# A change to a kernel

A Trainium2 kernel in raw Bass. Each change is traced through the code before it is run; then its result is given, and at the end why.

## The inputs

From the reference program:

~~~python
kernel_name = 'mk_seq_postln_d1_jaxref_r4_8f460c'
~~~

The reference program's inputs, by name, type and shape:

~~~text
L0_attn_x: float32 [1, 4096, 256]
L0_attn_Wd_q_w: float32 [256, 128]
L0_attn_Wd_q_b: float32 [128]
L0_attn_Wu_q_w: float32 [128, 256]
L0_attn_Wu_q_b: float32 [256]
L0_attn_Wq_r_w: float32 [128, 256]
L0_attn_Wq_r_b: float32 [256]
L0_attn_Wk_r_w: float32 [256, 256]
L0_attn_Wk_r_b: float32 [256]
L0_attn_Wd_kv_w: float32 [256, 128]
L0_attn_Wd_kv_b: float32 [128]
L0_attn_Wu_k_w: float32 [128, 256]
L0_attn_Wu_k_b: float32 [256]
L0_attn_Wu_v_w: float32 [128, 256]
L0_attn_Wu_v_b: float32 [256]
L0_attn_Wo_w: float32 [256, 256]
L0_attn_Wo_b: float32 [256]
L0_ffn_weight_int8: int8 [256, 256]
L0_ffn_weight_scale: float32 [256, 1]
L0_ffn_bias: float32 [256]
~~~

## The kernel

This version passes the check below. Parts that the changes do not touch are left out, as marked.

~~~python
import numpy as np
import concourse.bass as bass
from concourse import mybir
from contextlib import ExitStack
S = 4096
D = 256
DQ = 128
H = 16
HD = D // H
EPS = 1e-5
SCALE = 1.0 / float(np.sqrt(np.float32(H + DQ + DQ)))
CH = 512
NCH = S // CH
HALF = S // 2
TH = HALF // 128
NT = 2 * H
PAIRS = NT // 2
KT = S // 128
QB = HALF // CH
BATCHES1 = ((TH, 22), (22, 28), (28, KT))
BATCHES2 = ((0, 12), (12, 22), (22, KT))
UPPER = KT // 2
BY_VECTOR = (15, 30, 31)
FIRST_BY_VECTOR = (15,)
SLOTS, SLOT = 3, 2
D_BANK, OT = 6, 7
RING = 24
def by_vector(t):
    return BY_VECTOR if t else FIRST_BY_VECTOR
def head_blocks(t):
    low, high = ([kt for kt in half if kt not in by_vector(t)] for half in (range(UPPER), range(UPPER, KT)))
    both = min(len(low), len(high))
    blocks = [b for n in range(both) for j in range(QB) for b in ((low[n], j), (high[n], j))]
    return blocks + [(kt, j) for kt in low[both:] + high[both:] for j in range(QB)]
HEAD_BLOCKS = [head_blocks(t) for t in range(NT)]
GROUPS = [(t, blocks[n:n + SLOT]) for t, blocks in enumerate(HEAD_BLOCKS) for n in range(0, len(blocks), SLOT)]
STEPS_ALL = len(GROUPS)
HEAD_STEP = [next(g for g, (of, _) in enumerate(GROUPS) if of == t) for t in range(NT)] + [STEPS_ALL]
TILES = [(t, kt) for t in range(NT) for kt in by_vector(t)]
CYCLES = len(TILES)
PLACE = {(t, kt, j): (g * SLOT + k) % RING for g, (t, blocks) in enumerate(GROUPS) for k, (kt, j) in enumerate(blocks)}
PERIOD = (HEAD_STEP[2] - HEAD_STEP[1]) / len(BY_VECTOR)
SPREAD, BLOCK_PHASE, VALUE_PHASE = 0.9, 1, 0
HEAD_GAP = 6
COPY_EARLY = 3
START = 0
def block_step(n):
    c, j = divmod(n, QB)
    s = START + int(c * PERIOD + j * PERIOD * SPREAD / QB)
    while s % SLOTS != BLOCK_PHASE:
        s += 1
    return s
BLOCK_STEP = [min(block_step(n), STEPS_ALL - 1) for n in range(QB * CYCLES)]
assert BLOCK_STEP == sorted(BLOCK_STEP)
def make_values():
    at = [[] for _ in range(STEPS_ALL + 1)]
    step = 0
    for t in range(NT):
        first = HEAD_STEP[t]
        ready = [(first + n // SLOT, kt) for n, (kt, j) in enumerate(HEAD_BLOCKS[t]) if j == QB - 1]
        for kt in by_vector(t):
            last = QB * TILES.index((t, kt)) + 2 * QB - 1
            done = BLOCK_STEP[last] + 5 if last < len(BLOCK_STEP) else STEPS_ALL
            ready.append((max(done, first + HEAD_GAP + 6), kt))
        step = max(step, first + HEAD_GAP)
        for g, kt in sorted(ready):
            step = max(step, g)
            while step < STEPS_ALL and (step % SLOTS != VALUE_PHASE or len(at[step]) == 2):
                step += 1
            at[min(step, STEPS_ALL)].append((t, kt))
        step += 1
    return at
VALUES = make_values()
VALUE_ORDER = [v for at in VALUES for v in at]
assert [t for t, _ in VALUE_ORDER] == [t for t in range(NT) for _ in range(KT)]
VALUE_COUNT = {v: n + 1 for n, v in enumerate(VALUE_ORDER)}
VALUES_END = [max(s for s, at in enumerate(VALUES) if any(of == t for of, _ in at)) for t in range(NT)]
def ring_need(g):
    before = g - RING // SLOT
    return max(VALUE_COUNT[GROUPS[before][0], kt] for kt, _ in GROUPS[before][1]) if before >= 0 else 0
VALUES_FIRST = [min(s for s, at in enumerate(VALUES) if any(of == t for of, _ in at)) for t in range(NT)]
COPY_AFTER = {max(n for n, s in enumerate(BLOCK_STEP) if s <= VALUES_FIRST[t + 1] - COPY_EARLY): t for t in range(NT - 1)}
assert len(COPY_AFTER) == NT - 1
HK = 3 * HD
PROJECT_CYCLE = next(c for c in range(CYCLES) if BLOCK_STEP[QB * c + QB - 1] >= HEAD_STEP[TH + 1])
PROJECT_STEP = {BLOCK_STEP[QB * (PROJECT_CYCLE + n) + QB - 1] + 4: n for n in range(TH)}
STATS_BLOCK = QB * (PROJECT_CYCLE + TH)
NORM_BLOCK = STATS_BLOCK + TH + 12
assert len(PROJECT_STEP) == TH and NORM_BLOCK + TH + 8 < QB * CYCLES
KR = 6 * HD
KM = KR + 3
K_SCALE = 2.0 ** 6
Q_SCALE = float(np.float32(SCALE / np.log(2.0) * 2.0 ** 8))
UNIT = 2.0 ** 14
EXP_SCALE = float(np.float32(np.log(2.0) / UNIT))
SHIFT_K = -(2.0 ** 7)
LOWEST = -126.0 * UNIT
TO_BITS = 2.0 ** 23 / UNIT
LEAD = 0.013534166053898067
POLY = [float(np.float32(c / LEAD)) for c in
        (0.50996422, 0.31201605, 0.16661336, -0.0021252)]
V_SCALE = float(np.float32(LEAD / 2))
THETA = (np.float32(10000.0) ** (np.float32(-2.0) * np.arange(D // 2, dtype=np.float32))
         / np.float32(D // 2)).astype(np.float32)
TURNED = 32
assert not THETA[TURNED // 2:].any()
FRACTION = 0.55
SUM_LOW = 2.0 ** -88
SUM_HIGH = 2.0 ** 90
SHIFT_MOST = 126.0 / (1.0 - FRACTION) * FRACTION * UNIT / -SHIFT_K
SQUARE_MOST = 6.0e4 ** 2
MAGIC = 1.5 * 2.0 ** 23
W_DQ, W_DKV, W_KR, W_UK, W_QR, W_UQ, W_UV, W_O, W_END = np.cumsum(
    [0, 2 * DQ, 2 * DQ, 2 * D, D, D, D, D, 2 * D]).tolist()
B_DQ, B_DKV, B_KR, B_UK, B_QR, B_UQ, B_UV, B_END = 0, 1, 2, 4, 6, 8, 10, 12
def build(nc, xT_d, x_d, w_d, bias_d, rows_d, tab_d, sel_d, ident_d, w8_d, out_d,
# ... lines 117 to 120 left out
    int32 = mybir.dt.int32
    ALU = mybir.AluOpType
    ACT = mybir.ActivationFunctionType
    AX = mybir.AxisListType.X
    ds = bass.ds
    ctx = ExitStack()
    with ctx:
        def sb(name, shape, dt):
            return ctx.enter_context(nc.sbuf_tensor(name, shape, dt))
        def sem(name):
            return ctx.enter_context(nc.semaphore(name))
        def dram(name, shape, dt):
            return nc.dram_tensor(name, shape, dt).ap()
# ... lines 134 to 171 left out
        pool_a = sb("parts_or_sums", [128, 4 * 3 * CH], fp32)
# ... lines 173 to 175 left out
        o_raw, turned, row_inv = (pool_a[:, n * CH:(n + 1) * CH] for n in range(3))
# ... lines 177 to 194 left out
        arena = sb("arena", [128, 30 * 1024], fp32)
        def cut(at, shape, dt=fp32):
            n = int(np.prod(shape)) // (2 if dt in (bf16, fp16) else 1)
            a = arena[:, at:at + n]
            if dt != fp32:
                a = a.bitcast(dt)
            if len(shape) == 2:
                a = a.rearrange("p (a b) -> p a b", b=shape[1])
            return a
        K1 = 1024
        C = {n: [cut((2 * m + p) * K1, (2, CH)) for p in range(2)] for m, n in enumerate("kq")}
        A = {n: [cut(4 * K1 + (2 * m + p) * CH, (CH,)) for p in range(2)] for m, n in enumerate("kq")}
        B = {n: [cut(6 * K1 + (2 * m + p) * CH, (CH,))[0:TURNED, :] for p in range(2)] for m, n in enumerate("kq")}
# ... lines 208 to 210 left out
        sq = {n: cut((13 + 4 * m) * K1, (2, S), bf16) for m, n in enumerate("kq")}
        shift_row = cut(21 * K1, (HALF,), fp16)[0:1, :]
        V = arena[:, 22 * K1:30 * K1].rearrange("p (h t r) -> p h t r", h=H, r=HD)
        P = arena[:, 0:RING * CH]
        bits = arena[:, 12 * K1:14 * K1]
        mantissa = arena[:, 14 * K1:16 * K1]
        power = arena[:, 16 * K1:18 * K1]
        poly = [arena[:, (18 + 2 * p) * K1:(20 + 2 * p) * K1] for p in range(2)]
        Y = cut(22 * K1, (KT, D))
# ... lines 220 to 222 left out
        Z = [ctkv[:, :].rearrange("p (t n) -> p t n", n=D), cut(4 * K1, (TH, D))]
# ... lines 224 to 229 left out
        def heads_out(half, k, at, n, rows=slice(0, 128)):
            if half == 0:
                return ctkv[rows, k * HALF + at:k * HALF + at + n]
            return (bits, mantissa)[k][rows, at:at + n]
        PS = ctx.enter_context(nc.psum_tensor("PS", [128, 8 * CH], fp32))
        def bank(b, n=1):
            return PS[:, b * CH:(b + n) * CH]
        s_w = sem("first_weights_in")
# ... lines 238 to 254 left out
        s_m = sem("shifts_out")
# ... lines 256 to 319 left out
        fast, full = Attention("a_"), Attention("f_")
        b_qk = sem("block_scores")
        b_bits = sem("block_bits")
# ... lines 323 to 325 left out
        p_proj = sem("first_tiles_projected")
        p_added = sem("first_residuals_added")
        p_rs = sem("first_inverse_deviations")
        PV0, QK0, NORM0 = 2 * KT, 2, 14
        NSTEP = 7
        EV0, ST0, RP0 = 8, 16, 12
        GRP = 8
        STEPS = 8
        ROPE = 6
        E0 = EV0 + GRP * NCH
        VALUE_BANKS = [4, 5, 6, 7, 4, 5, 6, 7, 0, 1, 2, 3, 4, 5, 6, 7]
        def load_stack(sp, s, t, par):
            h = t % H
            for half in range(2):
                low = 64 * half
                for at, first, n in ((0, 0, 2), (2, 0, 1)):
                    sp.dma_start(Kst[par][low + HD * at:low + HD * (at + n), :],
                                 k_rows[first:first + n, ds(h, 1), :, half * HALF:(half + 1) * HALF]
                                 .rearrange("a h r c -> (a h) r c")).then_inc(s, 16)
                for at, first, n in ((0, 0, 1), (1, 0, 2)):
                    sp.dma_start(Qst[par][low + HD * at:low + HD * (at + n), :],
                                 q_rows[first:first + n, ds(t, 1), :, :]
                                 .rearrange("a h r c -> (a h) r c")).then_inc(s, 16)
        def load_shift(sp, s, t, par):
            for half in range(2):
                sp.dma_start(Qst[par][64 * half + HK:64 * half + HK + 1, :], m_rows[ds(t, 1), :]).then_inc(s, 16)
        STACK_INC = 10 * 16
        NOT_FIRST = [kt for kt in BY_VECTOR if kt not in FIRST_BY_VECTOR]
        assert NOT_FIRST == list(range(KT - len(NOT_FIRST), KT))
        ONES_ALL = 3 + len(by_vector(0)) + len(by_vector(1)) + 1
        def load_values(sp, s, t, par):
            sp.dma_start(Vh[par][:, :, 0:HD],
                         v_dram[ds(t % H, 1), :, :].rearrange("a p (t r) -> (a p) t r", r=HD)).then_inc(s, 16)
        def load_thirds(sp, s, t):
            h = t % H
            def head_rows(src, at, first, n, copies):
                part = src[first:first + n, ds(at, 1), :, :].rearrange("a h r c -> (a h) r c")
                return part if n == copies else part.broadcast_to([copies, HD, part.shape[2]])
            first = 0
            for n in (3, 2, 1):
                sp.dma_start(K3[HD * first:HD * (first + n), :], head_rows(k3_rows, h, 0, n, n)).then_inc(s, 16)
                sp.dma_start(Q3[HD * first:HD * (first + n), :], head_rows(q3_rows, t, 3 - n, 1, n)).then_inc(s, 16)
                first += n
        def store_head(sp, a, t, count, par):
            sp.wait_ge(a.norm, NORM0 + NSTEP * count + 5)
            for j in range(QB):
                sp.dma_start(o_rows[ds(t, 1), :, j * CH:(j + 1) * CH].rearrange("a r c -> (a r) c"),
                             o_norm[par][32 * j:32 * j + HD, :]).then_inc(a.out[par], 16)
        def attention_sync(sp, a, first, end):
            for t in range(first, end):
                par = t % 2
                sp.wait_ge(a.qk, QK0 + HEAD_STEP[t + 1])
                load_stack(sp, a.stack[par], t + 2, par)
                load_shift(sp, a.stack[par], t + 2, par)
                store_head(sp, a, t, t, par)
                load_values(sp, a.vh[par], t + 2, par)
        def load_heads(sp, a, half, parts):
            for par in range(2):
                sp.wait_ge(a.out[par], 1 + 16 * QB * (PAIRS // 2 if half == 0 else PAIRS - 1))
            for k, rows in parts:
                sp.dma_start(heads_out(half, k, 0, HALF, rows),
                             o_dram[half, k * 128 + rows.start:k * 128 + rows.stop, :]).then_inc(a.heads[half], 16)
        EVERY, MOST = slice(0, 128), slice(0, 128 - 2 * HD)
        def last_heads(sp, a):
            for par in range(2):
                first = 128 - (2 - par) * HD
                sp.wait_ge(a.norm, NORM0 + NSTEP * (NT - 2 + par) + 5)
                for j in range(QB):
                    sp.dma_start(heads_out(1, 1, j * CH, CH, slice(first, first + HD)),
                                 o_norm[par][32 * j:32 * j + HD, :]).then_inc(a.last, 16)
        def attention_tensor(pe, a):
            def score_block(out, par, kt, j):
                low = 64 * (kt // UPPER)
                at = kt % UPPER * 128
                return nc.tensor.matmul(out, Kst[par][low:low + HK + 1, at:at + 128],
                                        Qst[par][low:low + HK + 1, j * CH:(j + 1) * CH], start=True, stop=True)
            def scores(g):
                t, blocks = GROUPS[g]
                if g == HEAD_STEP[t]:
                    pe.wait_ge(a.stack[t % 2], STACK_INC * (t // 2 + 1))
                for k, (kt, j) in enumerate(blocks):
                    last = score_block(bank(g % SLOTS * SLOT + k), t % 2, kt, j)
                last.then_inc(a.qk, 1)
            def block(n):
                c, j = divmod(n, QB)
                t, kt = TILES[c]
                if j == 0 and kt == by_vector(t)[0]:
                    pe.wait_ge(a.stack[t % 2], STACK_INC * (t // 2 + 1))
                if j == 0 and PROJECT_CYCLE < c <= PROJECT_CYCLE + TH:
                    pe.wait_ge(p_added, c - PROJECT_CYCLE)
                if n:
                    pe.wait_ge(b_bits, n)
                score_block(bank(D_BANK), t % 2, kt, j).then_inc(b_qk, 1)
            def values(t, kt):
                first, last_kt = VALUE_ORDER[KT * t][1], VALUE_ORDER[KT * t + KT - 1][1]
                if kt == first:
                    pe.wait_ge(a.vh[t % 2], 16 * (t // 2 + 1))
                    if t:
                        pe.wait_ge(a.norm, NORM0 + NSTEP * (t - 1) + 1)
                    if t == 2:
                        pe.wait_ge(s_ones, ONES_ALL)
                vector = kt in by_vector(t)
                if vector:
                    c = TILES.index((t, kt))
                    pe.wait_ge(b_exp, c + 1)
                for j in range(QB):
                    at = None if vector else PLACE[t, kt, j]
                    moving = poly[c % 2][:, j * CH:(j + 1) * CH] if vector else P[:, at * CH:(at + 1) * CH]
                    last = nc.tensor.matmul(PS[32 * j:32 * j + 32, OT * CH:(OT + 1) * CH],
                                            Vh[t % 2][:, kt, :], moving, start=kt == first, stop=kt == last_kt)
                last.then_inc(a.pv, 1)
            def project_first(n):
                if n == 0:
                    pe.wait_ge(a.heads[0], 16 * 2)
                    pe.wait_ge(a.yb, KT)
                pe.wait_ge(b_bits, QB * (PROJECT_CYCLE + n + 1))
                project_tile(n, PS[:, D_BANK * CH:D_BANK * CH + D]).then_inc(p_proj, 1)
            bias_out()
            for g in range(SLOTS):
                scores(g)
# ... lines 446 to 457 left out
        def bias_out():
            for k in range(2):
                last = nc.tensor.matmul(PS[:, OT * CH:OT * CH + D], bv_wide[:, k, :],
                                        w[:, W_O + k * D:W_O + (k + 1) * D], start=k == 0, stop=k == 1)
            last.then_inc(s_bo, 1)
        def project_tile(t, out, cs=(0, 1), starts=True, stops=True):
            for c in cs:
                last = nc.tensor.matmul(out, heads_out(t // TH, c, t % TH * 128, 128),
                                        w[:, W_O + c * D:W_O + (c + 1) * D], start=c == 0 and starts, stop=c == 1 and stops)
            return last
        PROJECT = (5, 6, 7)
        def project_half(pe, a, half):
            pe.wait_ge(a.heads[half], 16 * 2)
            for g in range(TH // 2):
                n = TH // 2 * half + g
                if g >= len(PROJECT):
                    pe.wait_ge(a.added, n - len(PROJECT) + 1)
                for k in range(2):
                    at = PROJECT[g % len(PROJECT)] * CH + k * D
                    last = project_tile(2 * n + k, PS[:, at:at + D])
                last.then_inc(a.proj, 1)
            pe.wait_ge(a.added, TH // 2 * (half + 1))
        def serial_attention_tensor(pe, a):
            with pe.Fori(0, NT) as t:
                pe.wait_ge(a.stack[0], 7 * 16 * (t + 1))
                pe.wait_ge(a.vh[0], 16 * (t + 1))
                for kt in range(KT):
# ... lines 485 to 497 left out
        def serial_attention_scalar(act, a):
            with act.Fori(0, NT) as t:
                for kt in range(KT):
                    act.wait_ge(a.qk, QK0 + KT * t + kt + 1)
                    act.wait_ge(a.pv, PV0 + KT * t + kt)
                    nc.scalar.activation(P3, bank(0, QB), ACT.Exp, scale=EXP_SCALE,
                                         bias=small[:, 8 + (kt in BY_VECTOR):9 + (kt in BY_VECTOR)]).then_inc(a.exp, 1)
        def serial_attention_vector(dve, a):
            with dve.Fori(0, NT // 2) as i:
                for par in range(2):
                    norm(dve, a, 2 * i + par, i, par)
        def serial_attention_sync(sp, a):
            def one(t, par):
                sp.wait_ge(a.qk, QK0 + KT * t)
                load_thirds(sp, a.stack[0], t)
                sp.dma_start(Q3[KR:KM, :],
                             m3_rows[:, ds(t, 1), :].rearrange("a b c -> a (b c)")).then_inc(a.stack[0], 16)
                sp.wait_ge(a.pv, PV0 + KT * t)
                load_values(sp, a.vh[0], t, 0)
                store_head(sp, a, t, t, par)
# ... lines 518 to 526 left out
        def add_tiles(dve, a, n, b):
            y2 = Y[:, 2 * n:2 * n + 2, :]
            dve.wait_ge(a.proj, n + 1)
            nc.vector.tensor_tensor(y2, bank(b).rearrange("p (a b) -> p a b", a=2), y2, ALU.add).then_inc(a.added, 1)
        def add_half(dve, a, half):
            for g in range(TH // 2):
                add_tiles(dve, a, TH // 2 * half + g, PROJECT[g % len(PROJECT)])
        def tile_stats(s, n):
            for t in (2 * n, 2 * n + 1):
                nc.vector.bn_stats(bn[:, t, :], Y[:, t, :]).then_inc(s, 1)
        def tile_moments(s, n):
            for t in (2 * n, 2 * n + 1):
                nc.vector.bn_aggr(mv[:, t, :], bn[:, t, :]).then_inc(s, 1)
        def stats(dve, a, tiles):
            for t in tiles:
                nc.vector.bn_stats(bn[:, t, :], Y[:, t, :]).then_inc(a.bn, 1)
            dve.wait_ge(a.bn, tiles[-1] + 1)
            for t in tiles:
                nc.vector.bn_aggr(mv[:, t, :], bn[:, t, :]).then_inc(a.mv, 1)
        def deviation(s, first, end):
            nc.scalar.activation(rstd[:, first:end], mv[:, first:end, 1], ACT.Sqrt, bias=small[:, 6:7]).then_inc(s, 1)
        def inverse(dve, s, count, first, end):
            nc.vector.reciprocal(rstd[:, first:end], rstd[:, first:end]).then_inc(s, 1)
            dve.wait_ge(s, count + 1)
            nc.vector.scalar_tensor_tensor(out=nmr[:, first:end], in0=mv[:, first:end, 0], scalar=-1.0,
                                           in1=rstd[:, first:end], op0=ALU.mult, op1=ALU.mult).then_inc(s, 1)
        def norm_by_vector(s, tiles):
            for t in tiles:
                nc.vector.tensor_scalar(Y[:, t, :], Y[:, t, :], rstd[:, t:t + 1], nmr[:, t:t + 1],
                                        ALU.mult, ALU.add).then_inc(s, 1)
        def norm_by_scalar(s, tiles):
            for t in tiles:
                nc.scalar.activation(Y[:, t, :], Y[:, t, :], ACT.Identity, bias=nmr[:, t:t + 1],
                                     scale=rstd[:, t:t + 1]).then_inc(s, 1)
        def largest(s, q):
            nc.vector.tensor_reduce(absmax[:, q:q + 1], Y[:, 8 * q:8 * q + 8, :].rearrange("p t n -> p (t n)"),
                                    AX, ALU.max, apply_absolute_value=True).then_inc(s, 1)
        def add_out_bias(s):
            for t in range(KT):
                nc.gpsimd.tensor_tensor(Y[:, t, :], Y[:, t, :], bo, ALU.add).then_inc(s, 1)
        def add_ffn_bias(s, half, first=0, end=TH):
            for t in range(first, end):
                nc.gpsimd.tensor_tensor(Z[half][:, t, :], Y[:, TH * half + t, :], fb, ALU.add).then_inc(s, 1)
        VECTOR_ROUNDS = 7
        def scale_and_round(engine, part, s, done):
            q = qf[:, part * 1024:(part + 1) * 1024]
            engine.tensor_scalar(q, Y[:, 4 * part:4 * part + 4, :].rearrange("p t n -> p (t n)"), xs[:, 1:2], -128.0,
                                 ALU.mult, ALU.max).then_inc(s, 1)
            engine.wait_ge(s, done + 1)
            engine.tensor_scalar(q, q, 127.0, MAGIC, ALU.min, ALU.add).then_inc(s, 1)
        def attention_scalar(act, a):
            waited = 0
            for g, (t, blocks) in enumerate(GROUPS):
                if ring_need(g) > waited:
                    waited = ring_need(g)
                    act.wait_ge(a.pv, PV0 + waited)
                act.wait_ge(a.qk, QK0 + g + 1)
                k, at = len(blocks), g * SLOT % RING
                nc.scalar.activation(P[:, at * CH:(at + k) * CH], bank(g % SLOTS * SLOT, k),
                                     ACT.Exp, scale=EXP_SCALE).then_inc(a.exp, 1)
        def norm(dve, a, count, i, par):
            norm_copy(dve, a, count)
            norm_rest(dve, a, count, i, par)
        def norm_copy(dve, a, count):
            dve.wait_ge(a.pv, PV0 + KT * count + KT)
            nc.vector.tensor_copy(o_raw, bank(OT)).then_inc(a.norm, 1)
        def norm_rest(dve, a, count, i, par):
            base = NORM0 + NSTEP * count
            dve.wait_ge(a.norm, base + 1)
            nc.vector.transpose(turned, o_raw).then_inc(a.norm, 1)
            dve.wait_ge(a.norm, base + 2)
            sums = turned.rearrange("p (b r) -> p b r", r=32)[:, :, HD]
            nc.vector.reciprocal(sum_inv[:, :], sums).then_inc(a.norm, 1)
            dve.wait_ge(a.norm, base + 3)
            nc.vector.transpose(row_inv.rearrange("p (b r) -> p b r", r=32),
                                sum_inv[:, :].unsqueeze(2).to_broadcast([128, few, 32])).then_inc(a.norm, 1)
            dve.wait_ge(a.out[par], 1 + 16 * QB * i)
            dve.wait_ge(a.norm, base + 4)
            nc.vector.tensor_tensor(o_norm[par], o_raw, row_inv, ALU.mult).then_inc(a.norm, 1)
            nc.vector.scalar_tensor_tensor(out=sums_ok[:, :], in0=sums, scalar=sum_low,
                                           in1=sums_ok[:, :], op0=ALU.is_ge, op1=ALU.mult).then_inc(a.norm, 1)
            dve.wait_ge(a.norm, base + 6)
            nc.vector.scalar_tensor_tensor(out=sums_ok[:, :], in0=sums, scalar=SUM_HIGH,
                                           in1=sums_ok[:, :], op0=ALU.is_le, op1=ALU.mult).then_inc(a.norm, 1)
            dve.wait_ge(a.norm, base + 7)
        def block_bits(dve, n, j):
            dve.wait_ge(b_qk, n + 1)
            nc.vector.tensor_scalar(bits[:, j * CH:(j + 1) * CH].bitcast(int32), bank(D_BANK), LOWEST, TO_BITS,
                                    ALU.max, ALU.mult).then_inc(b_bits, 1)
        def split_bits(dve, n, between=None):
            dve.wait_ge(b_bits, QB * (n + 1))
            if n:
                dve.wait_ge(b_exp, n)
            nc.vector.tensor_scalar(mantissa.bitcast(int32), bits.bitcast(int32), 0x007FFFFF, 0x3F800000,
                                    ALU.bitwise_and, ALU.bitwise_or).then_inc(b_split, 1)
            if between is not None:
                between()
            nc.vector.tensor_scalar(power.bitcast(int32), bits.bitcast(int32), 0x7F800000, 0x40000000,
                                    ALU.bitwise_and, ALU.bitwise_xor).then_inc(b_split, 1)
        def poly_step(dve, a, c, j):
            t = poly[c % 2]
            if j == 0:
                dve.wait_ge(b_split, 2 * (c + 1))
                if c >= 2:
                    dve.wait_ge(a.pv, PV0 + VALUE_COUNT[TILES[c - 2]])
                nc.vector.scalar_tensor_tensor(out=t, in0=mantissa, scalar=POLY[3], in1=mantissa,
                                               op0=ALU.add, op1=ALU.mult).then_inc(b_poly, 1)
            else:
                dve.wait_ge(b_poly, 3 * c + j)
                last = nc.vector.scalar_tensor_tensor(out=t, in0=t, scalar=POLY[3 - j],
                                                      in1=power if j == 3 else mantissa,
                                                      op0=ALU.add, op1=ALU.mult)
                last.then_inc(b_exp if j == 3 else b_poly, 1)
        def attention_vector(dve, a, hooks):
            copied = None
            for c in range(CYCLES):
                for j in range(QB):
                    n = QB * c + j
                    if j == 0 and c:
                        dve.wait_ge(b_split, 2 * c)
                    block_bits(dve, n, j)
                    if copied is not None:
                        norm_rest(dve, a, copied, copied // 2, copied % 2)
                        copied = None
                    if c:
                        poly_step(dve, a, c - 1, j)
                    if n in COPY_AFTER:
                        copied = COPY_AFTER[n]
                        norm_copy(dve, a, copied)
                    if n in hooks:
                        hooks[n]()
                first = c - PROJECT_CYCLE
                split_bits(dve, c, (lambda: add_first(dve, first)) if 0 <= first < TH else None)
            if copied is not None:
                norm_rest(dve, a, copied, copied // 2, copied % 2)
            for j in range(QB):
                poly_step(dve, a, CYCLES - 1, j)
        def add_first(dve, n):
            dve.wait_ge(p_proj, n + 1)
            nc.vector.tensor_tensor(Y[:, n, :], PS[:, D_BANK * CH:D_BANK * CH + D], Y[:, n, :], ALU.add).then_inc(p_added, 1)
        block_ = ctx.enter_context(nc.Block())
        @block_.sync
        def _(sp):
            def load_x(c, par):
                sp.dma_start(xT[par], xT_d[:, ds(c * CH, CH)].rearrange("(k p) c -> p k c", k=2)).then_inc(s_x[par], 16)
            def load_tables(c, par):
                sp.dma_start(tab[par], tab_d[:, :, ds(c * CH, CH)]).then_inc(s_tab[par], 16)
# ... lines 674 to 685 left out
                def chunk_of(dst):
                    return dst.rearrange("(k p) c -> p k c", k=2)
                def q_chunk(src):
                    return src[ds(half, 1), :, ds((2 * ii + par) * CH, CH)].rearrange("a f c -> (a f) c")
# ... lines 690 to 699 left out
            def next_chunk(c, par):
                sp.wait_ge(s_mm, GRP * c + 5)
                load_x(c + 2, par)
                sp.wait_ge(s_rope, RP0 + ROPE * (c + 1))
                load_tables(c + 2, par)
# ... lines 705 to 776 left out
            def store(ready, count, first, end):
                sp.wait_ge(ready, count)
                sp.dma_start(out_d[first * 128:end * 128, :].rearrange("(t p) n -> p t n", p=128),
                             Y[:, first:end, :]).then_inc(e_out, 16)
# ... lines 781 to 788 left out
        def _(pe):
            pe.wait_ge(s_w, 48)
            def project(e, out_bank, lhsT, rhs):
                for k, (l, r) in enumerate(zip(lhsT, rhs)):
                    last = nc.tensor.matmul(bank(out_bank), l, r, start=k == 0, stop=k == len(lhsT) - 1)
                last.then_inc(s_mm, 1)
# ... lines 795 to 800 left out
                    def wcut(at, k=0, width=0, lo=0):
                        return w[:, at + k * width + lo:at + k * width + lo + 128]
                    def group(e, lhsT, rhs):
                        pe.wait_ge(s_ev, EV0 + GRP * (c - 1) + e + 1)
                        project(e, e, lhsT, rhs)
# ... lines 806 to 816 left out
            def make_values(first, end, evacuated):
                for n in range(first, end):
                    pe.wait_ge(s_ev, E0 + evacuated[n - first])
                    for k in range(2):
                        kt = 2 * n + k
                        at = VALUE_BANKS[n] * CH + k * D
                        last = nc.tensor.matmul(PS[:, at:at + D], ctkv[:, kt * 128:(kt + 1) * 128],
                                                w[:, W_UV:W_UV + D], start=True, stop=True)
                    last.then_inc(s_mm, 1)
            def lengths(n, half, first_bank):
                for c in range(NCH // 2):
                    for k in range(2):
                        at = half * HALF + c * CH
                        last = nc.tensor.matmul(PS[0:H, (first_bank + c) * CH:(first_bank + c + 1) * CH], sel[:, k, :],
                                                sq[n][:, k, at:at + CH], start=k == 0, stop=k == 1)
                last.then_inc(s_len, 1)
            DONE = ST0 + STEPS * NCH
# ... lines 834 to 856 left out
            attention_tensor(pe, fast)
            pe.wait_ge(fast.exp, STEPS_ALL)
            pe.wait_ge(fast.heads[1], 16 * 2)
            for t in range(TH, KT):
                if t == KT - 2:
                    pe.wait_ge(fast.norm, NORM0 + NSTEP * (NT - 1) + 1)
                if t % 2 == 0:
                    nc.tensor.matmul(bank(t % TH // 2), identb[0:1, :], zero_row[:, :], start=True, stop=False)
                project_tile(t, PS[:, t % TH * D:(t % TH + 1) * D], (0,), starts=False)
            pe.wait_ge(fast.last, 16 * 2 * QB)
            for t in range(TH, KT):
                last = project_tile(t, PS[:, t % TH * D:(t % TH + 1) * D], (1,), stops=t % 2 == 1)
# ... lines 869 to 871 left out
            pe.wait_ge(s_bad, 2)
            nc.tensor.matmul(PS[0:1, 0:1], small[:, 1:2], ones[:, 0:1], start=True, stop=True).then_inc(s_count, 1)
            pe.wait_ge(s_flag, 1)
            bad = pe.value_load(flag[0:1, 0:1], min_val=0, max_val=1)
            with pe.If(bad == 1):
                with pe.Fori(0, NT) as t:
# ... lines 878 to 885 left out
                    pe.wait_ge(g_red, 1 + HALF // 128 * (t + 1))
                    nc.tensor.transpose(PS[0:H, 0:128], gmax[:, :], ident[:, :]).then_inc(g_tr, 1)
                pe.wait_ge(g_m, 1 + 4 * NT)
                pe.wait_ge(fast.added, KT // 2)
                pe.wait_ge(t_rows, 1)
                serial_attention_tensor(pe, full)
                pe.wait_ge(full.yb, KT)
                pe.wait_ge(full.norm, NORM0 + NSTEP * (NT - 1) + 1)
                project_half(pe, full, 0)
                project_half(pe, full, 1)
                pe.wait_ge(full.am, 2)
            pe.wait_ge(e_am, 3)
            nc.tensor.transpose(PS[0:1, 0:128], small[:, 2:3], ident[:, :]).then_inc(e_t1, 1)
            pe.wait_ge(e_sc, 3)
            nc.tensor.matmul(PS[:, CH:CH + 2], ones[0:1, :], small[0:1, 4:6], start=True, stop=True).then_inc(e_t2, 1)
            def transposes(n):
                pe.wait_ge(e_qi, n + 1)
                if n >= 4:
                    pe.wait_ge(e_qt, n - 3)
                tb = bank(n % 4).bitcast(bf16)
                for c in range(2):
                    for t in range(4):
                        at = (c * 4 + t) * 128
                        last = nc.tensor.transpose(tb[:, at:at + 128], qi[:, 4 * n + t, c * 128:(c + 1) * 128],
                                                   identb[:, :])
                last.then_inc(e_tr, 1)
# ... lines 912 to 960 left out
            def values_out(first, end):
                for n in range(first, end):
                    act.wait_ge(s_mm, GRP * NCH + n + 1)
                    b = VALUE_BANKS[n]
                    for k in range(2):
                        kt = 2 * n + k
                        last = nc.scalar.activation(
                            V[:, :, kt, :], PS[:, b * CH + k * D:b * CH + (k + 1) * D].rearrange("p (h r) -> p h r", r=HD),
                            ACT.Copy, scale=V_SCALE if kt in BY_VECTOR else 1.0)
                    last.then_inc(s_ev, 1)
            def shifts(half, first_bank):
                act.wait_ge(s_len, 3 + half)
                act.wait_ge(s_dve, ST0 + STEPS * NCH + 4)
                nc.scalar.activation(shift[:, half * HALF:(half + 1) * HALF],
                                     PS[0:H, first_bank * CH:first_bank * CH + HALF], ACT.Sqrt,
                                     scale=kmax[:, 3:4]).then_inc(s_shift, 1)
# ... lines 977 to 1092 left out
        def _(dve):
# ... lines 1094 to 1161 left out
            dve.wait_ge(s_bo, 1)
            nc.vector.tensor_tensor(bo, PS[:, OT * CH:OT * CH + D], bo, ALU.add).then_inc(s_bo2, 1)
            def check_range():
                dve.wait_ge(s_range, 2)
                for n in range(3):
                    nc.vector.tensor_scalar(range_ok[:, n:n + 1], kmax[:, (2, 4, 5)[n]:(2, 4, 5)[n] + 1],
                                            SQUARE_MOST, None, ALU.is_le).then_inc(s_range, 1)
                dve.wait_ge(s_range, 5)
                nc.vector.tensor_tensor(kmax[:, 4:5], kmax[:, 4:5], kmax[:, 5:6], ALU.max).then_inc(s_range, 1)
                dve.wait_ge(s_range, 6)
                nc.vector.tensor_tensor(kmax[:, 4:5], kmax[:, 4:5], kmax[:, 3:4], ALU.mult).then_inc(s_range, 1)
                dve.wait_ge(s_range, 7)
                nc.vector.tensor_scalar(range_ok[:, 3:4], kmax[:, 4:5], SHIFT_MOST ** 2, None, ALU.is_le).then_inc(s_range, 1)
                dve.wait_ge(s_range, 8)
                for n in range(4):
# ... lines 1177 to 1180 left out
            def ffn_weights():
                nc.vector.tensor_tensor(wscaled, w8[:, :, :], fs2, ALU.mult).then_inc(s_wp, 1)
                for n in range(3):
                    dve.wait_ge(s_wp, 2 * n + 1)
                    nc.vector.tensor_copy(wparts[n], wscaled).then_inc(s_wp, 1)
                    if n < 2:
                        dve.wait_ge(s_wp, 2 * n + 2)
                        nc.vector.tensor_tensor(wscaled, wscaled, wparts[n], ALU.subtract).then_inc(s_wp, 1)
            def first_stats(n):
                if n < TH:
                    nc.vector.bn_stats(bn[:, n, :], Y[:, n, :]).then_inc(fast.bn, 1)
                if n:
                    dve.wait_ge(fast.bn, n)
                    nc.vector.bn_aggr(mv[:, n - 1, :], bn[:, n - 1, :]).then_inc(fast.mv, 1)
            def first_norms(n):
                if n == 0:
                    dve.wait_ge(p_rs, 4)
                norm_by_vector(fast.z, (n,))
            def first_largest(q):
                dve.wait_ge(fast.z, 8 * q + 8)
                largest(fast.am, q)
            hooks = {STATS_BLOCK + n: lambda n=n: first_stats(n) for n in range(TH + 1)}
            hooks.update({NORM_BLOCK + n: lambda n=n: first_norms(n) for n in range(TH)})
            hooks.update({NORM_BLOCK + TH + 4 * q: lambda q=q: first_largest(q) for q in range(2)})
            hooks.update({40: check_range, 50: ffn_weights})
            attention_vector(dve, fast, hooks)
            norm(dve, fast, NT - 1, (NT - 1) // 2, (NT - 1) % 2)
            nc.vector.tensor_reduce(small[:, 0:1], sums_ok[:, :], AX, ALU.min).then_inc(s_bad, 1)
            dve.wait_ge(s_bad, 1)
            nc.vector.tensor_scalar(small[:, 1:2], small[:, 0:1], -1.0, 1.0, ALU.mult, ALU.add).then_inc(s_bad, 1)
            for g in range(TH // 2 + 2):
                n = TH // 2 + g
# ... lines 1213 to 1224 left out
            dve.wait_ge(s_count, 1)
            nc.vector.tensor_scalar(flag[:, :], PS[0:1, 0:1], 1.0, None, ALU.min).then_inc(s_flag, 1)
            dve.wait_ge(fast.sd, 3)
            inverse(dve, fast.rs, 4, *BATCHES1[2])
# ... lines 1229 to 1232 left out
            with dve.If(bad == 1):
# ... lines 1234 to 1247 left out
                with dve.Fori(0, NT) as t:
                    for qt in range(HALF // 128):
                        dve.wait_ge(g_s, HALF // 128 * t + qt + 1)
                        nc.vector.reduce_max(gmax[:, qt:qt + 1], PS[:, :], AX).then_inc(g_red, 1)
                    dve.wait_ge(g_tr, t + 1)
                    dve.wait_ge(g_out, 1 + 16 * t)
# ... lines 1254 to 1320 left out
_A = "L0_attn_"
_F = "L0_ffn_"
def kernel(**inputs):
    import concourse.bacc as bacc
    from concourse.bass_utils import run_bass_kernel_spmd
    def get(name):
        return np.asarray(inputs[name])
    def fold(m):
        return m.reshape(-1, 128, m.shape[1]).transpose(1, 0, 2).reshape(128, -1)
    def columns(b):
        return b.reshape(-1, 128).T
    x = get(_A + "x").reshape(S, D)
    angle = (np.arange(S, dtype=np.float32)[None, :] * np.repeat(THETA[:TURNED // 2], 2)[:, None]).astype(np.float32)
    sign = np.tile(np.float32([-1, 1]), TURNED // 2)[:, None]
# ... lines 1335 to 1354 left out
    for name, a in arrays.items():
        given[name + "_dram"] = a = np.ascontiguousarray(a)
        args.append(nc.dram_tensor(name + "_dram", a.shape, mybir.dt.from_np(a.dtype), kind="ExternalInput").ap())
    args.append(nc.dram_tensor("out", (S, D), mybir.dt.float32, kind="ExternalOutput").ap())
# ... lines 1359 to 1362 left out
~~~

## The check

Each version is built for the chip and then run in the instruction-level simulator with its race detector on. The run must end, and the outputs must be finite and agree with the reference within bounds. A version can fail by a data race, a semaphore race, a deadlock, NaN or inf, wrong values, a read of memory that it has not written, or a refusal by the build. The simulator fills memory that was never written with NaN and refuses most reads of bytes that still belong to an earlier tile.

## Change 1, to the kernel above

~~~diff
--- before.py
+++ after.py
@@ -23,8 +23,8 @@
 BY_VECTOR = (15, 30, 31)
 FIRST_BY_VECTOR = (15,)
 SLOTS, SLOT = 3, 2
-D_BANK, OT = 6, 7
-RING = 24
+BANKS = (6, 7)
+RING = 30
 def by_vector(t):
     return BY_VECTOR if t else FIRST_BY_VECTOR
 def head_blocks(t):
@@ -39,53 +39,75 @@
 TILES = [(t, kt) for t in range(NT) for kt in by_vector(t)]
 CYCLES = len(TILES)
 PLACE = {(t, kt, j): (g * SLOT + k) % RING for g, (t, blocks) in enumerate(GROUPS) for k, (kt, j) in enumerate(blocks)}
-PERIOD = (HEAD_STEP[2] - HEAD_STEP[1]) / len(BY_VECTOR)
-SPREAD, BLOCK_PHASE, VALUE_PHASE = 0.9, 1, 0
-HEAD_GAP = 6
-COPY_EARLY = 3
-START = 0
-def block_step(n):
-    c, j = divmod(n, QB)
-    s = START + int(c * PERIOD + j * PERIOD * SPREAD / QB)
-    while s % SLOTS != BLOCK_PHASE:
-        s += 1
-    return s
-BLOCK_STEP = [min(block_step(n), STEPS_ALL - 1) for n in range(QB * CYCLES)]
-assert BLOCK_STEP == sorted(BLOCK_STEP)
+LAG = 6
+VALUE_PHASE = 0
+FIRST_BLOCKS = 14
+BEFORE = 4
+BEHIND = 5
+VECTOR_LATE = 4
+URGENT = 6
+def value_steps(t):
+    length = HEAD_STEP[t + 1] - HEAD_STEP[t]
+    steps = []
+    for k in range(KT):
+        s = HEAD_STEP[t] + LAG + k * length // KT
+        s += (VALUE_PHASE - s) % SLOTS
+        steps.append(min(s, STEPS_ALL))
+    return steps
+VALUE_STEPS = [value_steps(t) for t in range(NT)]
+TURN = [steps[0] for steps in VALUE_STEPS] + [STEPS_ALL]
+def make_block_steps():
+    steps = []
+    for t in range(NT):
+        first = TURN[t] + BEHIND if t else 0
+        last = TURN[t + 1] - BEFORE if t + 1 < NT else STEPS_ALL - 20
+        n = FIRST_BLOCKS if t == 0 else len(BY_VECTOR) * QB
+        n = min(n, QB * CYCLES - len(steps))
+        for k in range(n):
+            s = first + (last - first) * k // (n - 1)
+            s += s % SLOTS == VALUE_PHASE and k < n - 1
+            steps.append(s)
+    return steps
+BLOCK_STEP = make_block_steps()
+assert BLOCK_STEP == sorted(BLOCK_STEP) and len(BLOCK_STEP) == QB * CYCLES
+COPY_AFTER = {FIRST_BLOCKS - 1 + len(BY_VECTOR) * QB * t: t for t in range(NT - 1)}
+COPY_BLOCK = {t: n for n, t in COPY_AFTER.items()}
+def value_bank(t):
+    return BANKS[(t + 1) % 2]
+def block_bank(n):
+    return BANKS[sum(n > of for of in COPY_AFTER) % 2]
 def make_values():
     at = [[] for _ in range(STEPS_ALL + 1)]
-    step = 0
     for t in range(NT):
-        first = HEAD_STEP[t]
-        ready = [(first + n // SLOT, kt) for n, (kt, j) in enumerate(HEAD_BLOCKS[t]) if j == QB - 1]
+        places = {kt: [HEAD_STEP[t] + n // SLOT for n, (of, j) in enumerate(HEAD_BLOCKS[t]) if of == kt] for kt in range(KT)}
+        scalar = sorted((at_steps[-1], at_steps[0], kt) for kt, at_steps in places.items() if at_steps)
+        vector = []
         for kt in by_vector(t):
             last = QB * TILES.index((t, kt)) + 2 * QB - 1
-            done = BLOCK_STEP[last] + 5 if last < len(BLOCK_STEP) else STEPS_ALL
-            ready.append((max(done, first + HEAD_GAP + 6), kt))
-        step = max(step, first + HEAD_GAP)
-        for g, kt in sorted(ready):
-            step = max(step, g)
-            while step < STEPS_ALL and (step % SLOTS != VALUE_PHASE or len(at[step]) == 2):
-                step += 1
-            at[min(step, STEPS_ALL)].append((t, kt))
-        step += 1
+            vector.append((BLOCK_STEP[last] + VECTOR_LATE if last < len(BLOCK_STEP) else STEPS_ALL, kt))
+        for s in VALUE_STEPS[t]:
+            urgent = scalar and scalar[0][1] + RING // SLOT - 1 < s + URGENT
+            if vector and not urgent and (vector[0][0] <= s or not scalar):
+                at[max(s, min(vector[0][0], STEPS_ALL))].append((t, vector.pop(0)[1]))
+            else:
+                s = max(s, min(scalar[0][0], STEPS_ALL))
+                at[s].append((t, scalar.pop(0)[2]))
     return at
 VALUES = make_values()
 VALUE_ORDER = [v for at in VALUES for v in at]
 assert [t for t, _ in VALUE_ORDER] == [t for t in range(NT) for _ in range(KT)]
 VALUE_COUNT = {v: n + 1 for n, v in enumerate(VALUE_ORDER)}
-VALUES_END = [max(s for s, at in enumerate(VALUES) if any(of == t for of, _ in at)) for t in range(NT)]
 def ring_need(g):
     before = g - RING // SLOT
     return max(VALUE_COUNT[GROUPS[before][0], kt] for kt, _ in GROUPS[before][1]) if before >= 0 else 0
-VALUES_FIRST = [min(s for s, at in enumerate(VALUES) if any(of == t for of, _ in at)) for t in range(NT)]
-COPY_AFTER = {max(n for n, s in enumerate(BLOCK_STEP) if s <= VALUES_FIRST[t + 1] - COPY_EARLY): t for t in range(NT - 1)}
-assert len(COPY_AFTER) == NT - 1
 HK = 3 * HD
 PROJECT_CYCLE = next(c for c in range(CYCLES) if BLOCK_STEP[QB * c + QB - 1] >= HEAD_STEP[TH + 1])
-PROJECT_STEP = {BLOCK_STEP[QB * (PROJECT_CYCLE + n) + QB - 1] + 4: n for n in range(TH)}
+PROJECT_STEP = {min(BLOCK_STEP[QB * (PROJECT_CYCLE + n) + QB - 1] + 3, BLOCK_STEP[QB * (PROJECT_CYCLE + n + 1)] - 1): n for n in range(TH)}
 STATS_BLOCK = QB * (PROJECT_CYCLE + TH)
 NORM_BLOCK = STATS_BLOCK + TH + 12
+def project_bank(n):
+    return block_bank(QB * (PROJECT_CYCLE + n) + QB - 1)
+OT = value_bank(0)
 assert len(PROJECT_STEP) == TH and NORM_BLOCK + TH + 8 < QB * CYCLES
 KR = 6 * HD
 KM = KR + 3
@@ -211,7 +233,12 @@
         sq = {n: cut((13 + 4 * m) * K1, (2, S), bf16) for m, n in enumerate("kq")}
         shift_row = cut(21 * K1, (HALF,), fp16)[0:1, :]
         V = arena[:, 22 * K1:30 * K1].rearrange("p (h t r) -> p h t r", h=H, r=HD)
-        P = arena[:, 0:RING * CH]
+        RING_A, RING_B = 24, 5
+        def ring(at, n=1):
+            if at < RING_A:
+                return arena[:, at * CH:(at + n) * CH]
+            return pool_a[:, (RING_B + at - RING_A) * CH:(RING_B + at - RING_A + n) * CH]
+        assert RING_A % SLOT == 0 and RING_B + RING - RING_A <= 12
         bits = arena[:, 12 * K1:14 * K1]
         mantissa = arena[:, 14 * K1:16 * K1]
         power = arena[:, 16 * K1:18 * K1]
@@ -413,15 +440,17 @@
                     pe.wait_ge(a.stack[t % 2], STACK_INC * (t // 2 + 1))
                 if j == 0 and PROJECT_CYCLE < c <= PROJECT_CYCLE + TH:
                     pe.wait_ge(p_added, c - PROJECT_CYCLE)
+                if n - 1 in COPY_AFTER:
+                    pe.wait_ge(a.norm, NORM0 + NSTEP * COPY_AFTER[n - 1] + 1)
                 if n:
                     pe.wait_ge(b_bits, n)
-                score_block(bank(D_BANK), t % 2, kt, j).then_inc(b_qk, 1)
+                score_block(bank(block_bank(n)), t % 2, kt, j).then_inc(b_qk, 1)
             def values(t, kt):
                 first, last_kt = VALUE_ORDER[KT * t][1], VALUE_ORDER[KT * t + KT - 1][1]
                 if kt == first:
                     pe.wait_ge(a.vh[t % 2], 16 * (t // 2 + 1))
                     if t:
-                        pe.wait_ge(a.norm, NORM0 + NSTEP * (t - 1) + 1)
+                        pe.wait_ge(b_bits, COPY_BLOCK[t - 1] + 1)
                     if t == 2:
                         pe.wait_ge(s_ones, ONES_ALL)
                 vector = kt in by_vector(t)
@@ -430,8 +459,8 @@
                     pe.wait_ge(b_exp, c + 1)
                 for j in range(QB):
                     at = None if vector else PLACE[t, kt, j]
-                    moving = poly[c % 2][:, j * CH:(j + 1) * CH] if vector else P[:, at * CH:(at + 1) * CH]
-                    last = nc.tensor.matmul(PS[32 * j:32 * j + 32, OT * CH:(OT + 1) * CH],
+                    moving = poly[c % 2][:, j * CH:(j + 1) * CH] if vector else ring(at)
+                    last = nc.tensor.matmul(bank(value_bank(t))[32 * j:32 * j + 32, :],
                                             Vh[t % 2][:, kt, :], moving, start=kt == first, stop=kt == last_kt)
                 last.then_inc(a.pv, 1)
             def project_first(n):
@@ -439,7 +468,7 @@
                     pe.wait_ge(a.heads[0], 16 * 2)
                     pe.wait_ge(a.yb, KT)
                 pe.wait_ge(b_bits, QB * (PROJECT_CYCLE + n + 1))
-                project_tile(n, PS[:, D_BANK * CH:D_BANK * CH + D]).then_inc(p_proj, 1)
+                project_tile(n, bank(project_bank(n))[:, 0:D]).then_inc(p_proj, 1)
             bias_out()
             for g in range(SLOTS):
                 scores(g)
@@ -582,14 +611,17 @@
                     act.wait_ge(a.pv, PV0 + waited)
                 act.wait_ge(a.qk, QK0 + g + 1)
                 k, at = len(blocks), g * SLOT % RING
-                nc.scalar.activation(P[:, at * CH:(at + k) * CH], bank(g % SLOTS * SLOT, k),
+                if at == RING_A and g < RING:
+                    act.wait_ge(s_m, 16 * 2)
+                    act.wait_ge(a.stack[1], STACK_INC)
+                nc.scalar.activation(ring(at, k), bank(g % SLOTS * SLOT, k),
                                      ACT.Exp, scale=EXP_SCALE).then_inc(a.exp, 1)
         def norm(dve, a, count, i, par):
-            norm_copy(dve, a, count)
+            norm_copy(dve, a, count, OT)
             norm_rest(dve, a, count, i, par)
-        def norm_copy(dve, a, count):
+        def norm_copy(dve, a, count, b):
             dve.wait_ge(a.pv, PV0 + KT * count + KT)
-            nc.vector.tensor_copy(o_raw, bank(OT)).then_inc(a.norm, 1)
+            nc.vector.tensor_copy(o_raw, bank(b)).then_inc(a.norm, 1)
         def norm_rest(dve, a, count, i, par):
             base = NORM0 + NSTEP * count
             dve.wait_ge(a.norm, base + 1)
@@ -611,16 +643,14 @@
             dve.wait_ge(a.norm, base + 7)
         def block_bits(dve, n, j):
             dve.wait_ge(b_qk, n + 1)
-            nc.vector.tensor_scalar(bits[:, j * CH:(j + 1) * CH].bitcast(int32), bank(D_BANK), LOWEST, TO_BITS,
+            nc.vector.tensor_scalar(bits[:, j * CH:(j + 1) * CH].bitcast(int32), bank(block_bank(n)), LOWEST, TO_BITS,
                                     ALU.max, ALU.mult).then_inc(b_bits, 1)
-        def split_bits(dve, n, between=None):
+        def split_bits(dve, n):
             dve.wait_ge(b_bits, QB * (n + 1))
             if n:
                 dve.wait_ge(b_exp, n)
             nc.vector.tensor_scalar(mantissa.bitcast(int32), bits.bitcast(int32), 0x007FFFFF, 0x3F800000,
                                     ALU.bitwise_and, ALU.bitwise_or).then_inc(b_split, 1)
-            if between is not None:
-                between()
             nc.vector.tensor_scalar(power.bitcast(int32), bits.bitcast(int32), 0x7F800000, 0x40000000,
                                     ALU.bitwise_and, ALU.bitwise_xor).then_inc(b_split, 1)
         def poly_step(dve, a, c, j):
@@ -638,32 +668,30 @@
                                                       op0=ALU.add, op1=ALU.mult)
                 last.then_inc(b_exp if j == 3 else b_poly, 1)
         def attention_vector(dve, a, hooks):
-            copied = None
             for c in range(CYCLES):
                 for j in range(QB):
                     n = QB * c + j
                     if j == 0 and c:
                         dve.wait_ge(b_split, 2 * c)
                     block_bits(dve, n, j)
-                    if copied is not None:
-                        norm_rest(dve, a, copied, copied // 2, copied % 2)
-                        copied = None
                     if c:
                         poly_step(dve, a, c - 1, j)
                     if n in COPY_AFTER:
-                        copied = COPY_AFTER[n]
-                        norm_copy(dve, a, copied)
+                        t = COPY_AFTER[n]
+                        norm_copy(dve, a, t, value_bank(t))
+                        norm_rest(dve, a, t, t // 2, t % 2)
                     if n in hooks:
                         hooks[n]()
-                first = c - PROJECT_CYCLE
-                split_bits(dve, c, (lambda: add_first(dve, first)) if 0 <= first < TH else None)
-            if copied is not None:
-                norm_rest(dve, a, copied, copied // 2, copied % 2)
+                if 0 <= c - PROJECT_CYCLE < TH:
+                    add_first(dve, c - PROJECT_CYCLE)
+                split_bits(dve, c)
             for j in range(QB):
                 poly_step(dve, a, CYCLES - 1, j)
+            norm_copy(dve, a, NT - 1, value_bank(NT - 1))
+            norm_rest(dve, a, NT - 1, (NT - 1) // 2, (NT - 1) % 2)
         def add_first(dve, n):
             dve.wait_ge(p_proj, n + 1)
-            nc.vector.tensor_tensor(Y[:, n, :], PS[:, D_BANK * CH:D_BANK * CH + D], Y[:, n, :], ALU.add).then_inc(p_added, 1)
+            nc.vector.tensor_tensor(Y[:, n, :], bank(project_bank(n))[:, 0:D], Y[:, n, :], ALU.add).then_inc(p_added, 1)
         block_ = ctx.enter_context(nc.Block())
         @block_.sync
         def _(sp):
@@ -858,7 +886,7 @@
             pe.wait_ge(fast.exp, STEPS_ALL)
             pe.wait_ge(fast.heads[1], 16 * 2)
             for t in range(TH, KT):
-                if t == KT - 2:
+                if t == TH + 2 * value_bank(NT - 1):
                     pe.wait_ge(fast.norm, NORM0 + NSTEP * (NT - 1) + 1)
                 if t % 2 == 0:
                     nc.tensor.matmul(bank(t % TH // 2), identb[0:1, :], zero_row[:, :], start=True, stop=False)
@@ -1204,7 +1232,6 @@
             hooks.update({NORM_BLOCK + TH + 4 * q: lambda q=q: first_largest(q) for q in range(2)})
             hooks.update({40: check_range, 50: ffn_weights})
             attention_vector(dve, fast, hooks)
-            norm(dve, fast, NT - 1, (NT - 1) // 2, (NT - 1) % 2)
             nc.vector.tensor_reduce(small[:, 0:1], sums_ok[:, :], AX, ALU.min).then_inc(s_bad, 1)
             dve.wait_ge(s_bad, 1)
             nc.vector.tensor_scalar(small[:, 1:2], small[:, 0:1], -1.0, 1.0, ALU.mult, ALU.add).then_inc(s_bad, 1)
~~~

### Trace

1. The diff in order.
   - Constants: `D_BANK` goes; `BANKS = (6, 7)` and `RING = 30` come.
   - Schedules: `BLOCK_STEP`, `COPY_AFTER`, `VALUES` and `PROJECT_STEP` are rebuilt; `value_bank`, `block_bank`, `project_bank` and `OT = value_bank(0)` appear.
   - `ring()`: slots 24..29 move into `pool_a`.
   - `block()` gains a wait on `a.norm`; `values()` waits on `b_bits` instead of `a.norm`.
   - The exp adds waits on `s_m` and `a.stack[1]` at slot 24.
   - `norm_copy` takes a bank; `norm_rest` follows at once; `add_first` moves ahead of `split_bits`.
   - The final norm moves into `attention_vector`; the tail projection waits at `TH + 2 * value_bank(NT - 1)`.

2. Counts. Head 0 has 31*4 = 124 blocks, so 62 groups. Every other head has 116, so 58 groups. `STEPS_ALL` = 62 + 31*58 = 1860, `CYCLES` = 94, blocks = 376. `TURN[1]`: 62+6 = 68, rounded to 69. Epoch 0 therefore has last = 65 and steps 1, 5, 10, 16, 20 ... 61, 65. Epochs 1..30 take 12 blocks each, reaching 374. The last epoch takes min(12, 2) = 2, at `TURN[31]+5` and 1840. The length assertion holds, and n-1 = 1 avoids a division by zero.

3. Banks. `COPY_AFTER` is {13:0, 25:1, ..., 373:30}. Blocks 0..13 use bank 6 and head 0's values use bank 7. Blocks 14..25 use bank 7 and head 1's values use bank 6. Epoch e always has blocks in `BANKS[e%2]` and values in the other. Can block 14 overwrite head 0's sums? It waits `NORM0 + 0 + 1`, which `norm_copy` of bank 7 posts. Can head 1's first value overwrite block 13 in bank 6? It waits `b_bits` >= 14, posted by the read of block 13. Both directions are ordered by completions.

4. Is there a cycle at the handover? DVE at block 13 does `block_bits`, then a poly step, then waits for pv of all 32 of head 0. PE's last head 0 value sits before step 69. Head 0's vector tile needs `b_exp` 1, made at block 7. For head t the third vector tile ends its polynomial at block 12t+7, ahead of the copy at 12t+13. PE issues those values without needing anything after the copy, and block 12t+14 comes at `TURN+5`. No cycle.

5. Polynomial buffers. `poly_step(c-1, 0)` at block 4c waits for the value of tile c-3. For a head's first tile that is block 12t+4; PE is held only at block 12t+6, about `TURN+22`, and the value is placed at `TURN`. The urgency test there reads 0+14 < s+6 with s at most 8 relative, so it is false and the vector tile goes first. The second tile is ready at block 12t+3 plus 4 steps and needed by 12t+10; the third is ready at 12t+7 plus 4 and needed before the next head. All fit.

6. Ring deadlines. Group g reuses group g-15, so a tile whose first group is 4m must have its value issued by relative step 4m+14. With two vector tiles ahead, value steps reach about 6+1.8125(2m+3)+2 = 3.6m+13.4, inside the limit. With three ahead the bound is 3.6m+15.3, safe from m = 4; the third becomes ready near relative step 38, where m is about 8. Head 0 steps 1.94 per value with a vector tile at step 39, also inside. The last head puts tile 30 at 1844 and tile 31 at 1860. `s = max(s, min(scalar[0][0], STEPS_ALL))` keeps scalar tiles at or after their last group.

7. `ring()`. Slots 22 and 23 end at arena column 12*1024, exactly where `bits` starts. Slots 24..29 are `pool_a` slices 5..10 of 12; `o_raw`, `turned` and `row_inv` are slices 0..2. Groups always have two blocks and 24 is even, so none straddles. First use is group 12, which waits for the shift outputs and for the first stack load of head 1. That load needs the stored rows, which were the contents of the parts buffer. Group 27 repeats the waits harmlessly. The lines naming other slices of `pool_a` are left out, so no clash can be shown. The next increment of `a.stack[1]` comes only after PE has passed head 1's stack wait, so 160 is unambiguous.

8. Stack reuse. `load_stack` for t+2 waits only for scores of head t. Blocks of head t end at 12t+3, the second block of epoch t, about `TURN[t]+9`, well before `HEAD_STEP[t+1]`. The Trainium skill's TensorE page says matmuls complete in program order, so the later score increment covers them.

9. Projection. `HEAD_STEP[17]` = 990, epoch 16 ends at block 205 step 992, so block 207 gives `PROJECT_CYCLE` = 51. `project_bank(0)` = bank 7. Block 206 already waited for that bank's copy, and `project_first` waits `b_bits` 208. Epochs change between blocks congruent 1 and 2 mod 4, while projections lie between 3 and 0, so a projection never straddles. The next block with j = 0 waits `p_added`, hence `b_bits` for the last block of the epoch also covers `add_first`. DVE's wait in `add_first` comes after tile c-1's exponential, so PE's values up to the projection step have what they need. Head 15's norm comes at block 193, long before.

10. Start of bank 7. `bias_out` writes it and DVE reads it into `bo`. Block 1 at step 5 waits `b_bits` 1, posted by DVE after that read; the first value is at step 6. DVE is a strict FIFO, so the order stands; further waits in `attention_tensor` are left out.

11. Norm counts. 31 copies plus the final one, each with seven increments, match `NSTEP`. `norm_rest` starts after `a.norm` base+1, and its last wait, base+7, protects `o_raw` for the next copy. The `a.out` wait concerns head t-2, stored earlier. The final copy reads bank 6.

12. Tail. `value_bank(31)` = 6, so the wait is at t = 28, just before bank 6 is zeroed. Bank 7 at t = 30 held block 375, whose read precedes `b_exp` 94, awaited by the last value. Sync's loads into `bits` and `mantissa` rest on waits in left-out lines, and the loop lines of `attention_tensor` are also unseen.

13. Weighing. The riskiest new access is the score block written to the bank that held the previous head's sums; `pe.wait_ge(a.norm, NORM0 + NSTEP * COPY_AFTER[n - 1] + 1)` closes it, and `pe.wait_ge(b_bits, COPY_BLOCK[t - 1] + 1)` closes the reverse. What remains is unseen use of `pool_a` slices 5..10, which would be a race. The printed lines show no fault, so the forecast is a pass.

Verdict before the run: it passes the check (chance of passing: 80 in 100).

### Result

The version passed the check. It also gave the right result on a Trainium2 chip.

## Why change 1 passed

A near version failed with a data race:

~~~text
PsumBankConflict: PSUM bank conflict (core 0): PE WRITE(PS) and the earlier DVE READ(PS) both use PSUM bank 6, partitions 0-31, and nothing orders them: the earlier instruction is DVE instruction #1326 and engine PE is only synchronized with DVE instructions through #1325.
Prior Instruction I-21243 : DVE TensorCopy wait:S[a_value_products]>=1088 out=[dt.float32@parts_or_sums_set:[[6144, 128], [1, 512]]] in=[dt.float32@PS_set+3072:[[4096, 128], [1, 512]]]  update:S[a_normalised_step]++1
[cut]
~~~

From that version to this one:

~~~diff
--- before.py
+++ after.py
@@ -887,5 +887,5 @@
             pe.wait_ge(fast.heads[1], 16 * 2)
             for t in range(TH, KT):
-                if t == KT - 2:
+                if t == TH + 2 * value_bank(NT - 1):
                     pe.wait_ge(fast.norm, NORM0 + NSTEP * (NT - 1) + 1)
                 if t % 2 == 0:
~~~

The easiest break is the tail projection. `value_bank(NT - 1)` is `BANKS[32 % 2]`, bank 6, so head 31's sums now lie there, and the last `norm_copy` reads that bank. PE reuses it at t = 28, because `bank(t % TH // 2)` is `bank(6)`. The line `if t == TH + 2 * value_bank(NT - 1):` gives 16 + 12 = 28, so the wait on `fast.norm` stands before the zeroing matmul.

The near version kept `t == KT - 2`, which is t = 30 and guards bank 7. Its message names a DVE TensorCopy waiting for 1088 = `PV0` 64 + 32*32, reading at offset 3072 = 6*512. That is head 31's copy. The PE write is not identified; it is likely the zeroing matmul at t = 28. In the starting kernel the sums were always in bank 7, so t = 30 was right.

The rule comes from the message and from the Trainium skill's PSUM page: two engines on one bank and quadrant must be ordered.

During the heads, `block()` waits for the copy of the old sums, and `values()` waits on `b_bits` for the last block read. These two waits order both directions of each bank swap.

The trace in hindsight. The forecast was right. Step 12 decided the near version's risk, finding bank 6, t = 28 and the moved wait; steps 3 and 4 closed the swaps inside the loop. Step 13 ranked a different access as riskiest, but both of its waits hold.

Step 6 is false in "The last head puts tile 30 at 1844". It is ready at 1844, but the value steps go 1842, then 1845, and `max(s, ...)` places it at 1845. The conclusion stands.

Step 12 is false in "awaited by the last value". The last four values of head 31 all fall at step 1860, and vector tile 31, which waits for `b_exp` 94, is the first of them; three scalar tiles follow. PE still passes that wait before the tail projection, so the order holds.

Step 7 rested on left-out lines for `pool_a` slices 5..10, and guessed what they held. Steps 10 and 12 also leaned on unseen waits. The passing run settles these doubts for the simulator; the chip run only shows a right result.

To carry over. When an accumulator starts alternating between PSUM banks, recompute which bank the last round leaves in use, and check that every later wait guarding a fixed bank stands before that bank's first reuse.
